# A change to a kernel

A Trainium2 kernel in raw Bass. Each change is traced through the code before it is run; then its result is given, and at the end why.

## The inputs

From the reference program:

~~~python
kernel_name = 'mk_gnn_resnorm_d1_gnn_r8_a9337d'
_drawn_inputs = setup_inputs
def setup_inputs(seed: int=0):
    np.random.seed(seed)
    _w = jnp.asarray
    def _rec_inputs():
        import jax
        import jax.numpy as jnp
        _gk = jax.random.key(seed)
        x = -0.000202 + 1 * jax.random.normal(jax.random.fold_in(_gk, 1), (12500, 64), jnp.float32)
        _s = jax.random.randint(jax.random.fold_in(_gk, 2), (100000,), 0, 12500, jnp.int32)
        _d = jax.random.randint(jax.random.fold_in(_gk, 3), (100000,), 0, 12500, jnp.int32)
        _loop = jnp.arange(12500, dtype=jnp.int32)
        src = jnp.concatenate([_s, _d, _loop])
        dst = jnp.concatenate([_d, _s, _loop])
        _o = jnp.argsort(dst, stable=True)
        src = src[_o]
        dst = dst[_o]
        edge_attr_16 = -5.3897e-05 + 0.999841 * jax.random.normal(jax.random.fold_in(_gk, 11), (212500, 16), jnp.float32)
        return (x, src, dst, edge_attr_16)
    x, src, dst, edge_attr_16 = _rec_inputs()
    def _L0_gnn_setup():
        import jax, jax.numpy as jnp
        import numpy as np
        N, E, D, ED, H, O = (12500, 200000, 64, 16, 64, 64)
        key = jax.random.key(seed)
        ks = jax.random.split(key, 8)
        fan_in = 2 * D + ED
        s = 1.0 / np.sqrt(fan_in)
        return {'x': jax.random.normal(ks[0], (N, D), dtype=jnp.float32), 'edge_attr': jax.random.normal(ks[1], (E, ED), dtype=jnp.float32), 'edge_index': jax.random.randint(ks[2], (2, E), 0, N, dtype=jnp.int32), 'W1': jax.random.normal(ks[3], (fan_in, H), dtype=jnp.float32) * s, 'b1': jnp.zeros((H,), dtype=jnp.float32), 'W2': jax.random.normal(ks[4], (2 * H + ED, H), dtype=jnp.float32) * s, 'b2': jnp.zeros((H,), dtype=jnp.float32), 'W3': jax.random.normal(ks[5], (2 * H + ED, O), dtype=jnp.float32) * s, 'b3': jnp.zeros((O,), dtype=jnp.float32)}
    _L0_gnn_all = _L0_gnn_setup()
    _L0_gnn_in = {k: v for k, v in _L0_gnn_all.items() if k in ('W1', 'b1', 'W2', 'b2', 'W3', 'b3')}
    del _L0_gnn_all
    return {'x': x, 'src': src, 'dst': dst, 'edge_attr_16': edge_attr_16, 'L0_gnn_W1': _L0_gnn_in['W1'], 'L0_gnn_b1': _L0_gnn_in['b1'], 'L0_gnn_W2': _L0_gnn_in['W2'], 'L0_gnn_b2': _L0_gnn_in['b2'], 'L0_gnn_W3': _L0_gnn_in['W3'], 'L0_gnn_b3': _L0_gnn_in['b3']}
def setup_inputs(seed=0):
    import zlib
    import numpy as np
    out = dict(_drawn_inputs(seed))
    spreads = {'L0_gnn_b1': (0.0, 0.1), 'L0_gnn_b2': (0.0, 0.577), 'L0_gnn_b3': (0.0, 0.8)}
    factors = {}
    for name, (base, spread) in spreads.items():
        noise = np.random.default_rng([zlib.crc32(name.encode()), seed]).standard_normal(out[name].shape)
        drawn = base * np.exp(spread * noise) if base else spread * noise
        out[name] = jnp.asarray(drawn.astype(out[name].dtype))
    for name, factor in factors.items():
        out[name] = (out[name] * factor).astype(out[name].dtype)
    return out
~~~

## The kernel

This version passes the check below. Parts that the changes do not touch are left out, as marked.

~~~python
import concourse.bass as bass
from concourse import mybir
from contextlib import ExitStack
def gnn_kernel(nc, x, src, dst, edge_attr, weights, out):
    fp32 = mybir.dt.float32
    bf16 = mybir.dt.bfloat16
    fp16 = mybir.dt.float16
    fp8 = mybir.dt.float8e4
    i32 = mybir.dt.int32
    u8 = mybir.dt.uint8
    ALU = mybir.AluOpType
    ACT = mybir.ActivationFunctionType
    X = mybir.AxisListType.X
    N, D = x.shape
    E, ED = edge_attr.shape
    P = nc.NUM_PARTITIONS
    LAYERS = len(weights)
    L = 125
    TILES = N // L
    T = 4
    B = T * L
    BATCHES = TILES // T
    W = 5
    CHUNKS = B // W
    ALL_CHUNKS = N // W
    KEYS = TILES * W
    COLS = KEYS + W
    assert TILES * L == N and CHUNKS == TILES and BATCHES * T == TILES
    FAR = 125
    DENSE = B - FAR
    NEAR = 5
    GW = DENSE // NEAR
    BUILDS = DENSE // W
    PIECES = 5
    SPAN = BATCHES // PIECES
# ... lines 36 to 45 stand in the diff
    J = 11
    FJ = 18
    ROWS = [0, 112, L]
    PER_BATCH = NEAR + 1
    GROUPS = BATCHES * PER_BATCH
    GROUP_CHUNKS = GW // W
    GROUP = P * J
    FAR_GROUP = P * FJ
    STEPS = E // P
    TABLE = -(-(STEPS + 1) // 4) * 4
    TABLE_Q = TABLE // 4
    BANK = 512
    assert TABLE_Q <= BANK and COLS <= BANK and E % P and NEAR * GROUP_CHUNKS * W == DENSE
# ... lines 59 to 62 left out
    DMA = 16
    LOWS = 5
    KEY_RING = 7
    RING = 4
    BUILD = 5
    AROWS = 3 * ED + 1
    OWN = D + AROWS
# ... lines 70 to 75 left out
    SPLIT_AT = [1, 13, 22, 36, 45, 58]
    NODES_AT = [63, 66, 68, 70, 72]
    FAR_PIECE = FJ // len(FAR_MASK_AT)
# ... lines 79 to 87 stand in the diff
    far_starts_d = nc.dram_tensor("far_starts", (BATCHES,), fp32).ap()
    slow_acc = nc.dram_tensor("slow_acc", (N, S), fp32).ap()
    ctx = ExitStack()
    with ctx:
        def sb(name, shape, dt=fp32):
            return ctx.enter_context(nc.sbuf_tensor(name, shape, dt))
        def sem(name):
            return ctx.enter_context(nc.semaphore(name))
        parts_flat = sb("parts", [P, 2 * TILES * PARTS * D], bf16)
        parts = parts_flat[:, :].rearrange("p (k t a d) -> p k t a d", k=2, t=TILES, a=PARTS)
        blocks_flat = sb("blocks", [P, 2 * BLOCK], fp8)
        blocks = blocks_flat[:, :].rearrange("p (k c) -> p k c", k=2)[:, :, 0:COLUMNS].rearrange("p k (t s) -> p k t s", s=DENSE)
        block_words = blocks_flat[:, :].bitcast(bf16).rearrange("p (k c) -> p k c", k=2)
# ... lines 101 to 105 left out
        lows = second.rearrange("p (b c) -> p b c", b=BATCHES)[:, :, 2 * BUILDS:3 * BUILDS]
        x_stage = slots[0:L, :, SLOT // 2 - T * D:SLOT // 2].rearrange("p b (t d) -> p b t d", d=D)
        assert 3 * BUILDS <= SLOT - 2 * T * D
        from_one = sb("from_one", [P, KEYS], fp16)
# ... lines 110 to 116 stand in the diff
        dst_stage = sb("dst_stage", [P, RING, J], i32)
        group_start = sb("group_start", [1, GROUPS], i32)
        far_rows = sb("far_rows", [P, 2, FJ, PARTS * D], bf16)
        far_masks = sb("far_masks", [P, 2, FJ, FAR], fp8)
        far_src = sb("far_src", [P, BATCHES, FJ], i32)
        far_dst = sb("far_dst", [P, BATCHES, FJ], i32)
        w_src = [sb(f"w_src{n}", [2 * D, D]) for n in range(LAYERS)]
        w_own = [sb(f"w_own{n}", [OWN, D]) for n in range(LAYERS)]
# ... lines 125 to 132 stand in the diff
        often = sb("often", [L, BATCHES])
        found_of = sb("found_of", [L, LISTS])
        mean = sb("mean", [L, T])
        var = sb("var", [L, T])
        std = sb("std", [L, T])
        rstd = sb("rstd", [L, T])
        eps = sb("eps", [P, 1])
        ones = sb("ones", [P, 1])
        flags = sb("flags", [1, 5])
        flag_rows = sb("flag_rows", [L, 6])
        bad = sb("bad", [1, 1], i32)
        assert KEY_RING * COLS >= 4 * T * D
# ... lines 145 to 147 left out
        def early(width, dt, rows=L):
            at = cursor[0]
            cursor[0] += width * 4
            assert cursor[0] <= 2 * BLOCK
            return blocks_flat[0:rows, at:at + width * 4].bitcast(dt)
        dst_w = early((LISTS + 1) * 2 * P, i32).rearrange("p (k e) -> p k e", e=2 * P)
# ... lines 154 to 159 stand in the diff
        starts = early(LISTS + 1, fp32)
        run_of = early(1, fp32)
        ones_row = early(P, fp32, rows=1)
        sampled = far_rows[:, :, :, :].rearrange("p k j c -> p (k j c)")
        table = sampled[0:1, 0:2 * TABLE].bitcast(i32)
        table_f = sampled[0:1, 2 * TABLE:4 * TABLE].bitcast(fp32)
# ... lines 166 to 171 stand in the diff
        build = ps[:, 0:BUILD, :]
        def acc_ps(g, at=slice(0, DENSE)):
            return ps[:, 5 if g < BATCHES or g % 2 else 0, at]
        turn_ps = ps[0:D, 6, 0:B]
        z_ps = ps[0:L, 6, 0:T * D].rearrange("p (t d) -> p t d", d=D)
        attr_ps = ps[D:OWN, 7, 0:B]
        table_ps = ps[0:L, 0:4, 0:TABLE_Q]
        deg_ps = ps[0:L, 7, BANK - T:BANK]
        flag_ps = ps[0:1, 7, 0:P + 2]
# ... lines 181 to 191 stand in the diff
        starts_ready = sem("starts_ready")
        starts_stored = sem("starts_stored")
        start_row_loaded = sem("start_row_loaded")
# ... lines 195 to 207 left out
        parts_stored = [sem(f"parts_stored{n}") for n in range(LAYERS)]
# ... lines 209 to 226 left out
        counts_stored = [sem(f"counts_stored{k}") for k in range(2)]
        often_seen = sem("often_seen")
        block_loaded = [[sem(f"block_loaded{k}_{q}") for q in range(4)] for k in range(2)]
# ... lines 230 to 232 left out
        h_loaded = [sem(f"h_loaded{k}") for k in range(2)]
# ... lines 234 to 239 left out
        nodes_ready = sem("nodes_ready")
        nodes_stored = [sem(f"nodes_stored{k}") for k in range(2)]
# ... lines 242 to 247 left out
        ALL = LAYERS * BATCHES
        LAST = (LAYERS - 1) * BATCHES
        def slow_buf(at, width, dt=fp32, rows=P):
# ... lines 251 to 281 left out
        slow_loaded = [[sem(f"slow_loaded{n}_{k}") for k in range(3)] for n in range(LAYERS)]
        slow_gathered = [sem(f"slow_gathered{n}") for n in range(LAYERS)]
# ... lines 284 to 288 left out
        slow_scattered = [sem(f"slow_scattered{n}") for n in range(LAYERS)]
# ... lines 290 to 306 left out
        def slow_sp(sp):
            sp.wait_ge(slow_cleared, 1)
            for layer, (w, b) in enumerate(weights):
# ... lines 310 to 326 left out
                with sp.Fori(0, TILES) as t:
# ... lines 328 to 333 left out
                    table = feats[layer + 1] if layer < LAYERS - 1 else out
                    sp.dma_start(table[bass.ds(t * L, L), :], slow_out).then_inc(slow_stored, DMA)
            sp.wait_ge(slow_stored, (LAYERS * TILES + 1) * DMA)
# ... lines 337 to 360 left out
        def slow_dve(dve):
# ... lines 362 to 364 left out
            for layer in range(LAYERS):
# ... lines 366 to 380 left out
                with dve.Fori(0, TILES) as t:
# ... lines 382 to 393 left out
                    else:
# ... lines 395 to 400 left out
                        nc.vector.tensor_reduce(var[:, 0:1], slow_sq, axis=X, op=ALU.add).then_inc(slow_var, 1)
                        dve.wait_ge(slow_std, t + 1)
                        ordered_step(nc.vector.reciprocal(rstd[:, 0:1], std[:, 0:1]), 7)
                        nc.vector.tensor_scalar(slow_out, slow_z, rstd[:, 0:1], None, ALU.mult).then_inc(slow_ready, 1)
        def slow_pe(pe):
            for layer in range(LAYERS):
# ... lines 407 to 416 left out
                with pe.Fori(0, TILES) as t:
# ... lines 418 to 420 left out
                    nc.tensor.transpose(slow_h_ps, slow_h, ident[0:L, 0:L])
                    nc.tensor.transpose(slow_sums_ps, slow_sums, ident[0:L, 0:L]).then_inc(slow_tile_turned, 1)
# ... lines 423 to 425 left out
        def load_h(engine, g):
            layer, b = divmod(g, BATCHES)
# ... lines 428 to 438 stand in the diff
            if g < BATCHES + 2:
                engine.wait_ge(attr_stored[g % 2], ((g - 2) // 2 + 1) * DMA)
            engine.wait_ge(conv_ready, g - 1)
            engine.dma_start(own_sb[D:OWN, g % 2, :], attr_sums[b, :, :]).then_inc(attr_loaded[g % 2], DMA)
        def load_x(engine, g):
            b = g - LAST
            if b >= 2:
                engine.wait_ge(nodes_ready, g - 1)
            table = x[b * B:(b + 1) * B, :].rearrange("(t p) d -> p t d", p=L)
            for r in range(2):
                rows = slice(ROWS[r], ROWS[r + 1])
# ... lines 450 to 460 stand in the diff
        def store_attr(engine, b):
            engine.wait_ge(attr_kept, b + 1)
            engine.dma_start(attr_sums[b, :, :], own_sb[D:OWN, b % 2, :]).then_inc(attr_stored[b % 2], DMA)
        def store_parts(engine, g):
            layer, b = divmod(g, BATCHES)
            engine.wait_ge(parts_ready, g + 1)
            table = parts_d[layer + 1][b * B:(b + 1) * B, :].rearrange("(t p) c -> p t c", p=L)
            for r in range(2):
                rows = slice(ROWS[r], ROWS[r + 1])
                engine.dma_start(table[rows, :, :],
                                 parts[rows, (layer + 1) % 2, b * T:(b + 1) * T, :, :].rearrange("p t a d -> p t (a d)")
                                 ).then_inc(parts_stored[layer + 1], DMA)
        def start_of(engine, n):
            size = GROUP if n % PER_BATCH < NEAR else FAR_GROUP
            return engine.value_load(group_start[0:1, n:n + 1], min_val=0, max_val=E - size)
# ... lines 476 to 481 left out
        def loads_of(g):
            return (g - BATCHES) // 2 + 1
        block = ctx.enter_context(nc.Block())
        @block.sync
        def _(sp):
            every = dst[0:STEPS * P].rearrange("(k e) -> e k", e=P)
            with nc.allow_non_contiguous_dma("every P-th target"):
                sp.dma_start(table[:, 0:STEPS], every[0:1, :]).then_inc(table_loaded, DMA)
# ... lines 490 to 501 left out
            def load_block(g, q):
                b = g % BATCHES
                words = slice(QUARTERS[q] * DENSE // 2, QUARTERS[q + 1] * DENSE // 2)
                if g >= BATCHES + 2:
# ... lines 506 to 517 stand in the diff
            x_table = parts_d[0].rearrange("(t p) c -> p t c", p=L)
            for half in range(2):
                rows = slice(ROWS[half], ROWS[half + 1])
# ... lines 521 to 524 left out
            with nc.allow_non_contiguous_dma("starts of the chunks"):
                sp.dma_start(starts_d.rearrange("(p k) -> p k", k=LISTS), starts[:, 0:LISTS]).then_inc(starts_stored, DMA)
                sp.dma_start(far_starts_d.rearrange("(b a) -> b a", a=1), starts[0:BATCHES, LISTS:LISTS + 1]
# ... lines 528 to 560 left out
            for g in range(BATCHES):
                for k in range(PER_BATCH):
# ... lines 563 to 565 left out
                    if g >= 1:
                        if k == 0:
                            store_attr(sp, g - 1)
                        elif k == 3 and g + 1 < BATCHES:
# ... lines 570 to 577 left out
            load_h(sp, BATCHES)
            load_attr(sp, BATCHES)
            for g in range(BATCHES + 1, ALL):
# ... lines 581 to 587 stand in the diff
                slow_sp(sp)
        @block.gpsimd
        def _(pool):
            nc.gpsimd.iota(first_node[:, 0:LISTS].rearrange("p (i l) -> p i l", l=PIECE), pattern=[[SPAN * B, PIECES], [RUN * W, PIECE]],
                           base=0, channel_multiplier=W, allow_small_or_imprecise_dtypes=True).then_inc(consts_ready, 1)
            nc.gpsimd.iota(first_node[0:BATCHES, LISTS:LISTS + 1], pattern=[[0, 1]], base=DENSE, channel_multiplier=B,
                           allow_small_or_imprecise_dtypes=True).then_inc(consts_ready, 1)
            nc.gpsimd.iota(run_of, pattern=[[0, 1]], base=0, channel_multiplier=1,
                           allow_small_or_imprecise_dtypes=True).then_inc(consts_ready, 1)
            nc.gpsimd.iota(from_one[:, :], pattern=[[1, KEYS]], base=1, channel_multiplier=0,
                           allow_small_or_imprecise_dtypes=True).then_inc(consts_ready, 1)
            nc.gpsimd.memset(ident[:, :], 0.0).then_inc(consts_ready, 1)
            pool.wait_ge(consts_ready, 5)
            nc.gpsimd.affine_select(out=ident[:, :], in_=ident[:, :], compare_op=ALU.not_equal, fill=1.0,
                                    base=0, pattern=[[-1, P]], channel_multiplier=1).then_inc(consts_ready, 1)
            def one_by_one(edges):
                return edges.rearrange("(e a) -> e a", a=1)
# ... lines 605 to 608 left out
            for i in range(PIECES):
                pool.wait_ge(bases_ready, i + 1)
                for k in range(i * PIECE, (i + 1) * PIECE):
                    gather_window(dst, dst_w, k, L, dst_landed[i])
                for k in range(i * PIECE, (i + 1) * PIECE):
                    gather_window(src, src_w, k, L, src_landed[i])
            gather_window(dst, dst_w, LISTS, BATCHES, far_window_landed)
# ... lines 616 to 642 left out
            for g in range(BATCHES, ALL):
# ... lines 644 to 649 left out
            with pool.If(worse > 0):
                slow_pool(pool)
        @block.scalar
# ... lines 653 to 658 stand in the diff
                for which, into in enumerate((keys, lows)):
                    act.wait_ge(keys_turned, 2 * i + which + 1)
                    nc.scalar.copy(into[:, i * SPAN:(i + 1) * SPAN, :].rearrange("p b (l r) -> p l b r", r=RUN),
                                   ps[:, 6 + which, 0:PIECE * L].rearrange("p (l b r) -> p l b r", l=PIECE, b=SPAN)
                                   ).then_inc(keys_kept, 1)
            keep_keys(0)
            act.wait_ge(x_staged, T * DMA)
            nc.scalar.copy(x_part(0), x_stage).then_inc(x_hi, 1)
            def keep_counts(b, n):
                c = b * BUILDS + n
# ... lines 669 to 710 stand in the diff
                        keep_counts(g + 1, n)
                    if g >= 1 and n == 73:
                        make_rows(g - 1)
# ... lines 714 to 722 left out
            for g in range(BATCHES, ALL):
                act.wait_ge(far_summed, g + 1)
                act.wait_ge(conv_ready, g)
                nc.scalar.copy(acc_sb, acc_ps(g, slice(0, B))).then_inc(acc_kept, 1)
                act.wait_ge(turned, g + 1)
                nc.scalar.copy(own_sb[0:D, g % 2, :], turn_ps).then_inc(h_kept, 1)
# ... lines 729 to 731 left out
                if g >= LAST:
                    act.wait_ge(var_ready, g - LAST + 1)
                    nc.scalar.activation(std[:, :], var[:, :], ACT.Sqrt, bias=eps[0:L, 0:1],
                                         scale=1.0 / D).then_inc(std_ready, 1)
# ... lines 736 to 739 left out
                if LAST <= g + 2 < ALL:
# ... lines 741 to 746 left out
        def _(dve):
            steps = [0]
            def ordered(ins):
                ins.then_inc(dve_step, 1)
                steps[0] += 1
# ... lines 752 to 757 stand in the diff
            nc.vector.memset(start_row[:, GROUPS:GROUPS + 1], float(E))
            ordered(nc.vector.memset(attr_parts[:, :, :, AROWS - 1:AROWS], 1.0))
            dve.wait_ge(consts_ready, 6)
            ordered(nc.vector.tensor_scalar(run_of, run_of, 1.0 / RUN, -0.48, ALU.mult, ALU.add))
            ordered(nc.vector.tensor_scalar(run_of, run_of, ROUND, None, ALU.add))
# ... lines 763 to 778 stand in the diff
                find_bases(range(i * PIECE, (i + 1) * PIECE), L).then_inc(bases_ready, 1)
            def firsts(rows, lists, width):
                return first_node[0:rows, lists].rearrange("p (k a) -> p k a", a=1).to_broadcast([rows, lists.stop - lists.start, width])
            def find_starts(rows, lists):
                mask = reached[0:rows, 0:lists.stop - lists.start, :]
                ordered(nc.vector.tensor_tensor(mask, dst_w[0:rows, lists, :], firsts(rows, lists, 2 * P), ALU.is_ge))
                ordered(nc.vector.tensor_reduce(rest_of[0:rows, lists], mask, axis=X, op=ALU.add))
            def sort_out(i):
                lists = slice(i * PIECE, (i + 1) * PIECE)
                dve.wait_ge(dst_landed[i], PIECE * DMA)
                find_starts(L, lists)
                dve.wait_ge(src_landed[i], PIECE * DMA)
                in_first = reached[:, :, 0:P]
                ordered(nc.vector.copy_predicated(dst_w[:, lists, P:2 * P], in_first, dst_w[:, lists, 0:P]))
                ordered(nc.vector.copy_predicated(src_w[:, lists, P:2 * P], in_first, src_w[:, lists, 0:P]))
                dst_of, src_of = dst_w[:, lists, P:2 * P], src_w[:, lists, P:2 * P]
                rel, low_of = dst_of.bitcast(fp32), src_of.bitcast(fp32)
                valid, tile_of = dst_w[:, lists, 0:P].bitcast(fp32), src_w[:, lists, 0:P].bitcast(fp32)
                nc.vector.tensor_tensor(rel, dst_of, firsts(L, lists, P), ALU.subtract)
                ordered(nc.vector.tensor_scalar(tile_of, src_of, 1.0 / L, -0.496, ALU.mult, ALU.add))
                nc.vector.tensor_scalar(valid, rel, 0.0, None, ALU.is_ge)
                ordered(nc.vector.tensor_scalar(tile_of, tile_of, ROUND, None, ALU.add))
                nc.vector.scalar_tensor_tensor(out=valid, in0=rel, scalar=float(W), in1=valid, op0=ALU.is_lt, op1=ALU.mult)
                ordered(nc.vector.tensor_scalar(tile_of, tile_of, ROUND, None, ALU.subtract))
                nc.vector.tensor_reduce(found_of[:, lists], valid, axis=X, op=ALU.add)
                nc.vector.scalar_tensor_tensor(out=rel, in0=tile_of, scalar=float(W), in1=rel, op0=ALU.mult, op1=ALU.add)
                ordered(nc.vector.scalar_tensor_tensor(out=low_of, in0=tile_of, scalar=float(-L), in1=src_of, op0=ALU.mult, op1=ALU.add))
                nc.vector.tensor_scalar(low_of, low_of, 1.0, None, ALU.add)
                nc.vector.scalar_tensor_tensor(out=rel, in0=rel, scalar=1.0, in1=valid, op0=ALU.add, op1=ALU.mult
                                               ).then_inc(keys_made, 1)
            def give_starts():
                lists = slice(LISTS, LISTS + 1)
# ... lines 811 to 814 left out
                nc.vector.scalar_tensor_tensor(out=starts[0:BATCHES, lists], in0=coarse[0:BATCHES, lists], scalar=float(2 * P),
                                               in1=rest_of[0:BATCHES, lists], op0=ALU.add, op1=ALU.subtract
                                               ).then_inc(starts_ready, 1)
            def place_groups():
                dve.wait_ge(start_row_loaded, PER_BATCH * DMA)
                ordered(nc.vector.tensor_tensor(group_len, start_row[:, 1:GROUPS + 1], start_row[:, 0:GROUPS], ALU.subtract))
                far_len = group_len.rearrange("a (b k) -> a b k", k=PER_BATCH)[:, :, NEAR:PER_BATCH]
                far_start = start_row[:, 0:GROUPS].rearrange("a (b k) -> a b k", k=PER_BATCH)[:, :, NEAR:PER_BATCH]
                ordered(nc.vector.tensor_scalar(far_len, far_len, float(GROUP - FAR_GROUP), None, ALU.add))
                ordered(nc.vector.tensor_reduce(flags[:, 2:3], group_len, axis=X, op=ALU.max))
                ordered(nc.vector.tensor_scalar(far_start, far_start, float(E - FAR_GROUP), None, ALU.min))
                nc.vector.tensor_scalar(group_start[:, :], start_row[:, 0:GROUPS], float(E - GROUP), None, ALU.min
                                        ).then_inc(group_start_ready, 1)
                nc.vector.tensor_scalar(flags[:, 2:3], flags[:, 2:3], float(GROUP) + 0.5, None, ALU.is_ge)
# ... lines 829 to 855 stand in the diff
                    dve.wait_ge(keys_kept, 2 * (b // SPAN + 1))
                if m >= 2:
# ... lines 858 to 865 stand in the diff
                if c >= KEY_RING:
                    dve.wait_ge(built, c - KEY_RING + 1)
                nc.vector.tensor_scalar(is_key[:, c % KEY_RING, 0:KEYS], from_one[:, :], keys[:, b, n:n + 1],
# ... lines 869 to 915 left out
            def keep_acc(g):
# ... lines 917 to 919 left out
                nc.vector.tensor_copy(acc_sb, acc_ps(g, slice(0, B))).then_inc(acc_kept, 1)
# ... lines 921 to 925 left out
            def keep_deg(b):
                dve.wait_ge(deg_turned, b + 1)
                nc.vector.tensor_copy(deg[:, b * T:(b + 1) * T], deg_ps).then_inc(deg_kept, 1)
            def keep_h(g):
                dve.wait_ge(turned, g + 1)
                nc.vector.tensor_copy(own_sb[0:D, g % 2, :], turn_ps).then_inc(h_kept, 1)
# ... lines 932 to 940 left out
            def take_nodes(g):
                dve.wait_ge(conv_ready, g + 1)
                if g:
                    dve.wait_ge(parts_ready, g)
                    dve.wait_ge(nodes_ready, g)
# ... lines 946 to 959 left out
            def make_nodes(g):
                layer, b = divmod(g, BATCHES)
                dve.wait_ge(conv_ready, g + 1)
                if g:
                    dve.wait_ge(*((parts_ready, g) if g <= LAST else (nodes_ready, g)))
                if 1 <= g <= LAST:
                    dve.wait_ge(nodes_ready, g)
                nc.vector.tensor_copy(z[:, :, :], z_ps).then_inc(conv_taken, 1)
                dve.wait_ge(conv_taken, g + 1)
                if layer < LAYERS - 1:
                    to = [parts[0:L, (layer + 1) % 2, b * T:(b + 1) * T, k, :] for k in range(PARTS)]
                    ordered(nc.vector.tensor_scalar(to[0], z[:, :, :], 0.0, None, ALU.max))
                    ordered(nc.vector.scalar_tensor_tensor(out=left[:, :, :], in0=z[:, :, :], scalar=0.0, in1=to[0],
                                                           op0=ALU.max, op1=ALU.subtract))
                    ordered(nc.vector.tensor_copy(to[1], left[:, :, :]))
                    nc.vector.tensor_tensor(to[2], left[:, :, :], to[1], ALU.subtract).then_inc(parts_ready, 1)
                    return
                n = g - LAST
                dve.wait_ge(x_loaded[g % 2], (n // 2 + 1) * 2 * DMA)
                ordered(nc.vector.tensor_tensor(z[:, :, :], z[:, :, :], x_rows[:, g % 2, :, :], ALU.add))
                ordered(nc.vector.tensor_reduce(mean[:, :], z[:, :, :], axis=X, op=ALU.add))
                ordered(nc.vector.scalar_tensor_tensor(out=z[:, :, :], in0=per_node(mean[:, :]), scalar=-1.0 / D,
                                                       in1=z[:, :, :], op0=ALU.mult, op1=ALU.add))
                ordered(nc.vector.tensor_tensor(left[:, :, :], z[:, :, :], z[:, :, :], ALU.mult))
# ... lines 984 to 991 stand in the diff
                nc.vector.tensor_reduce(flag_rows[:, 3:4], deg[:, :].rearrange("p (b t) -> p b t", t=T)[:, :, T - 1], axis=X, op=ALU.add)
                ordered(nc.vector.tensor_reduce(flag_rows[:, 4:5], found_of[:, :], axis=X, op=ALU.add))
                ordered(nc.vector.tensor_tensor(flag_rows[:, 5:6], flag_rows[:, 1:2], flag_rows[:, 3:4], ALU.subtract))
# ... lines 995 to 998 left out
                nc.vector.tensor_scalar(flags[:, 1:2], flag_ps[:, L:L + 1], float(E) - 0.5, None, ALU.is_lt)
                ordered(nc.vector.tensor_scalar(flags[:, 3:4], flag_ps[:, L + 1:L + 2], 0.5, None, ALU.is_ge))
                ordered(nc.vector.tensor_scalar(flags[:, 0:1], flags[:, 0:1], EXACT + 0.5, None, ALU.is_ge))
                ordered(nc.vector.tensor_reduce(flags[:, 4:5], flags[:, 0:4], axis=X, op=ALU.max))
# ... lines 1003 to 1064 left out
        def _(pe):
            pe.wait_ge(consts_ready, 6)
            pe.wait_ge(table_ready, 1)
            for q in range(4):
                last = nc.tensor.matmul(table_ps[:, q, :], ones_row[:, 0:L], table_f[:, q * TABLE_Q:(q + 1) * TABLE_Q],
                                        start=True, stop=True)
            last.then_inc(table_spread, 1)
            def turn_keys(i):
# ... lines 1073 to 1075 left out
                lists = slice(i * PIECE, (i + 1) * PIECE)
                for which, of in enumerate((dst_w, src_w)):
                    made = of[:, lists, P:2 * P].bitcast(fp32)
                    for l in range(PIECE):
                        last = nc.tensor.transpose(ps[:, 6 + which, l * L:(l + 1) * L], made[:, l, :], ident[0:L, 0:L])
                    last.then_inc(keys_turned, 1)
            turn_keys(0)
            pe.wait_ge(w_loaded, (4 + PARTS) * LAYERS * DMA)
            def build_chunk(b, n):
                c = b * BUILDS + n
                pe.wait_ge(keyed, c + 1)
                if c >= BUILD:
# ... lines 1088 to 1094 stand in the diff
                if t == 0:
                    if layer == 0:
                        pe.wait_ge(kept, (b + 1) * BUILDS)
                        if b == 0:
                            pe.wait_ge(x_split, 1)
                            pe.wait_ge(keys_kept, 2 * PIECES)
                    elif b == 0:
                        pe.wait_ge(parts_ready, g - 1)
                    if g >= 1:
                        pe.wait_ge(acc_kept, g if g <= BATCHES else g - 1)
# ... lines 1105 to 1111 stand in the diff
                layer = g // BATCHES
                for t in tiles:
                    side = t % 2 * D
                    last = nc.tensor.matmul(acc_ps(g)[side:side + D, :], parts[0:L, layer % 2, t, 2, :],
                                            blocks[0:L, g % 2, t, :], start=False, stop=(t >= TILES - 2))
                return last
            def sum_attr(b, k):
# ... lines 1119 to 1128 left out
                at = slice(k * GW, (k + 1) * GW) if k < NEAR else slice(DENSE, B)
                mask = masks[:, group % 2, :, :] if k < NEAR else far_masks[:, b % 2, :, :]
                for j in range(js):
                    last = nc.tensor.matmul(attr_ps[:, at], attr_parts[:, group % 2, j, 0:AROWS], mask[:, j, :],
                                            start=(j == 0), stop=(j == js - 1))
                last.then_inc(attr_summed, 1)
            def sum_far(g):
                at = slice(DENSE, B)
                pe.wait_ge(far_masked, far_masked_of(g))
                pe.wait_ge(far_landed[g % 2], (g // 2 + 1) * FJ * DMA)
                for j in range(FJ):
                    nc.tensor.matmul(acc_ps(g, at), far_rows[:, g % 2, j, 0:2 * D], far_masks[:, g % 2, j, :],
                                     start=(j == 0), stop=False)
                for j in range(FJ):
                    side = j % 2 * D
                    last = nc.tensor.matmul(acc_ps(g, at)[side:side + D, :], far_rows[:, g % 2, j, 2 * D:3 * D],
                                            far_masks[:, g % 2, j, :], start=False, stop=(j >= FJ - 2))
                last.then_inc(far_summed, 1)
            def turn_deg(b):
                pe.wait_ge(attr_kept, b + 1)
                if b:
                    pe.wait_ge(deg_kept, b)
                for t in range(T):
                    last = nc.tensor.matmul(deg_ps[:, t:t + 1], own_sb[D:OWN, b % 2, t * L:(t + 1) * L],
# ... lines 1153 to 1165 stand in the diff
                if tiles[0] == 0:
                    pe.wait_ge(h_kept, g + 1)
                    pe.wait_ge(acc_kept, g + 1)
                    if layer:
                        pe.wait_ge(attr_loaded[g % 2], loads_of(g) * DMA)
                    else:
                        pe.wait_ge(attr_kept, g + 1)
                for t in tiles:
                    at = slice(t * L, (t + 1) * L)
                    nc.tensor.matmul(z_ps[:, t, :], acc_flat[:, at], w_src[layer][:, :], start=True, stop=False)
                    last = nc.tensor.matmul(z_ps[:, t, :], own_sb[:, g % 2, at], w_own[layer][:, :],
                                            start=False, stop=True)
                if tiles[-1] == T - 1:
                    last.then_inc(conv_ready, 1)
            for g in range(-1, BATCHES):
                for u in range(UNITS):
# ... lines 1182 to 1196 left out
                    if g >= 0:
                        last = apply_narrow(g, unit)
                        if u == UNITS - 1:
                            last.then_inc(applied, 1)
# ... lines 1201 to 1211 left out
            for g in range(BATCHES, ALL):
                for q in range(4):
# ... lines 1214 to 1220 left out
                    last = apply_narrow(g, tiles)
                    last.then_inc(block_used[q], 1)
# ... lines 1223 to 1242 left out
                if g == BATCHES:
                    pe.wait_ge(flags_ready, 1)
                    nc.tensor.transpose(flag_ps[:, 0:L], flag_rows[:, 0:1], ident[0:L, 0:L])
                    for n in range(2):
                        last = nc.tensor.matmul(flag_ps[:, L + n:L + n + 1], flag_rows[:, 1 + n:2 + n], ones[0:L, :],
                                                start=True, stop=True)
                    last.then_inc(flags_turned, 1)
# ... lines 1250 to 1273 left out
~~~

## The check

Each version is built for the chip and then run in the instruction-level simulator with its race detector on. The run must end, and the outputs must be finite and agree with the reference within bounds. A version can fail by a data race, a semaphore race, a deadlock, NaN or inf, wrong values, a read of memory that it has not written, or a refusal by the build. The simulator fills memory that was never written with NaN and refuses most reads of bytes that still belong to an earlier tile.

## Change 1, to the kernel above

~~~diff
--- before.py
+++ after.py
@@ -36,10 +36,11 @@
     RUN = L // SPAN
     PIECE = BUILDS // RUN
     LISTS = PIECES * PIECE
+    ACT_LISTS = 2 * PIECE
     assert PIECES * SPAN == BATCHES and RUN * SPAN == L and PIECE * RUN == BUILDS
     COLUMNS = (TILES + 1) * DENSE
     BLOCK = -(-COLUMNS // 4) * 4
-    PIECE_AT = [0, 16, 24, 32, 40]
+    PIECE_AT = [0, 7, 14, 28, 40]
     WORDS = TILES * DENSE // 2
     PAUSES = [0, 6, 12]
     QUARTERS = [0, 24, 50, 74, TILES]
@@ -79,9 +80,9 @@
     assert FAR_PIECE * len(FAR_MASK_AT) == FJ
     assert BUILDS % LOWS == 0 and len(SUM_AFTER) == PER_BATCH and NODES_AT[-1] < BUILDS
     S = D + ED + 1
-    rows_d = [nc.dram_tensor(f"rows_{n}", (BATCHES, L, T, D), fp32).ap() for n in range(1, LAYERS)]
+    rows_d = [nc.dram_tensor(f"rows_{n}", (BATCHES, P, T, D), fp32).ap() for n in range(1, LAYERS)]
     feats = [x] + [nc.dram_tensor(f"feats_{n}", (N, D), fp32).ap() for n in range(1, LAYERS)]
-    counts = nc.dram_tensor("counts", (BATCHES, L, WORDS), bf16).ap()
+    counts = nc.dram_tensor("counts", (BATCHES, P, WORDS), bf16).ap()
     parts_d = [nc.dram_tensor(f"parts_{n}", (N, PARTS * D), bf16).ap() for n in range(LAYERS)]
     attr_sums = nc.dram_tensor("attr_sums", (BATCHES, AROWS, B), fp32).ap()
     starts_d = nc.dram_tensor("starts", (L * LISTS,), fp32).ap()
@@ -110,7 +111,7 @@
         ident = sb("ident", [P, P])
         is_key_flat = sb("is_key", [P, KEY_RING * (COLS + 1)], bf16)
         is_key = is_key_flat[:, :].rearrange("p (k c) -> p k c", k=KEY_RING)
-        is_low = sb("is_low", [P, 2, LOWS, L], bf16)
+        is_low = sb("is_low", [P, 2, LOWS, P], bf16)
         masks = sb("masks", [P, 2, J, GW], bf16)
         attr_stage = sb("attr_stage", [P, RING, FJ * ED])
         attr_parts = sb("attr_parts", [P, 2, FJ, AROWS + 1], bf16)
@@ -125,8 +126,8 @@
         acc_flat = sb("acc_sb", [P, B])
         acc_sb = acc_flat[:, :]
         own_sb = sb("own_sb", [OWN, 2, B])
-        h_rows = sb("h_rows", [L, 2, T, D])
-        node_rows = sb("node_rows", [L, 2, T, D])
+        h_rows = sb("h_rows", [P, 2, T, D])
+        node_rows = sb("node_rows", [P, 2, T, D])
         z = sb("z", [L, T, D])
         left = sb("left", [L, T, D])
         deg = sb("node_deg", [L, TILES])
@@ -154,6 +155,7 @@
         src_w = early(LISTS * 2 * P, i32).rearrange("p (k e) -> p k e", e=2 * P)
         reached = early(PIECE * 2 * P, i32).rearrange("p (k e) -> p k e", e=2 * P)
         first_node = early(LISTS + 1, fp32)
+        half_before = early(LISTS + 1, fp32)
         coarse = early(LISTS + 1, fp32)
         rest_of = early(LISTS + 1, fp32)
         base_ints = early(LISTS + 1, i32)
@@ -166,6 +168,7 @@
         below = sampled[0:L, 0:2 * TABLE].bitcast(fp32)
         table_rows = sampled[0:L, 2 * TABLE:4 * TABLE].bitcast(fp32)
         assert 4 * TABLE <= 2 * FJ * PARTS * D
+        signs = attr_stage[:, :, :].rearrange("p s c -> p (s c)")[0:L, 0:TABLE // 2].bitcast(bf16)
         start_row = acc_flat[0:1, 0:GROUPS + 1]
         group_len = own_sb[0:1, 0, 0:GROUPS]
         ps = ctx.enter_context(nc.psum_tensor("ps", [P, 8, BANK], fp32))
@@ -181,11 +184,14 @@
         def per_node(v):
             return v.rearrange("p (t a) -> p t a", a=1).to_broadcast([L, T, D])
         consts_ready = sem("consts_ready")
+        rows_cleared = sem("rows_cleared")
         table_loaded = sem("table_loaded")
         table_ready = sem("table_ready")
         table_spread = sem("table_spread")
         table_kept = sem("table_kept")
         bases_ready = sem("bases_ready")
+        halves_ready = sem("halves_ready")
+        signed = sem("signed")
         dst_landed = [sem(f"dst_landed{i}") for i in range(PIECES)]
         src_landed = [sem(f"src_landed{i}") for i in range(PIECES)]
         far_window_landed = sem("far_window_landed")
@@ -428,11 +434,18 @@
             if g >= 2:
                 engine.wait_ge(turned, g - 1)
             if layer:
-                engine.wait_ge(nodes_stored[(g - BATCHES) % 2], ((g - BATCHES) // 2 + 1) * 2 * DMA)
-            table = rows_d[layer - 1][b, :, :, :] if layer else x[b * B:(b + 1) * B, :].rearrange("(t p) d -> p t d", p=L)
-            for r in range(2):
-                rows = slice(ROWS[r], ROWS[r + 1])
-                engine.dma_start(h_rows[rows, g % 2, :, :], table[rows, :, :]).then_inc(h_loaded[g % 2], DMA)
+                engine.wait_ge(nodes_stored[(g - BATCHES) % 2], node_stores(g - BATCHES))
+            if layer:
+                engine.dma_start(h_rows[:, g % 2, :, :], rows_d[layer - 1][b, :, :, :]).then_inc(h_loaded[g % 2], DMA)
+            else:
+                table = x[b * B:(b + 1) * B, :].rearrange("(t p) d -> p t d", p=L)
+                for r in range(2):
+                    rows = slice(ROWS[r], ROWS[r + 1])
+                    engine.dma_start(h_rows[rows, g % 2, :, :], table[rows, :, :]).then_inc(h_loaded[g % 2], DMA)
+        def h_loads(g):
+            return sum(1 if k >= BATCHES else 2 for k in range(g % 2, g + 1, 2)) * DMA
+        def node_stores(g):
+            return sum(2 if k >= LAST else 1 for k in range(g % 2, g + 1, 2)) * DMA
         def load_attr(engine, g):
             b = g % BATCHES
             engine.wait_ge(attr_stored[b % 2], (b // 2 + 1) * DMA)
@@ -450,11 +463,11 @@
                 engine.dma_start(x_rows[rows, g % 2, :, :], table[rows, :, :]).then_inc(x_loaded[g % 2], DMA)
         def store_nodes(engine, g):
             layer, b = divmod(g, BATCHES)
+            engine.wait_ge(nodes_ready, g + 1)
             if layer < LAYERS - 1:
-                table = rows_d[layer][b, :, :, :]
-            else:
-                table = out[b * B:(b + 1) * B, :].rearrange("(t p) d -> p t d", p=L)
-            engine.wait_ge(nodes_ready, g + 1)
+                engine.dma_start(rows_d[layer][b, :, :, :], node_rows[:, g % 2, :, :]).then_inc(nodes_stored[g % 2], DMA)
+                return
+            table = out[b * B:(b + 1) * B, :].rearrange("(t p) d -> p t d", p=L)
             for r in range(2):
                 rows = slice(ROWS[r], ROWS[r + 1])
                 engine.dma_start(table[rows, :, :], node_rows[rows, g % 2, :, :]).then_inc(nodes_stored[g % 2], DMA)
@@ -506,12 +519,9 @@
                     sp.wait_ge(block_used[q], g - BATCHES - 1)
                 else:
                     sp.wait_ge(applied, g - 1)
-                    sp.wait_ge(counts_stored[g % 2], ((g - 2) // 2 + 1) * 2 * DMA)
-                sp.wait_ge(counts_stored[b % 2], (b // 2 + 1) * 2 * DMA)
-                for r in range(2):
-                    rows = slice(ROWS[r], ROWS[r + 1])
-                    sp.dma_start(block_words[rows, g % 2, words], counts[b, rows, words]
-                                 ).then_inc(block_loaded[g % 2][q], DMA)
+                    sp.wait_ge(counts_stored[g % 2], ((g - 2) // 2 + 1) * DMA)
+                sp.wait_ge(counts_stored[b % 2], (b // 2 + 1) * DMA)
+                sp.dma_start(block_words[:, g % 2, words], counts[b, :, words]).then_inc(block_loaded[g % 2][q], DMA)
             for g in range(2):
                 load_h(sp, g)
             sp.wait_ge(x_split, 1)
@@ -581,7 +591,7 @@
                 for q in range(4):
                     load_block(g, q)
             for k in range(2):
-                sp.wait_ge(nodes_stored[k], (ALL + 1 - k) // 2 * 2 * DMA)
+                sp.wait_ge(nodes_stored[k], node_stores(ALL - 1 - (ALL - 1 - k) % 2))
             sp.wait_ge(bad_ready, 1)
             worse = sp.value_load(bad[0:1, 0:1], min_val=0, max_val=1)
             with sp.If(worse > 0):
@@ -653,6 +663,14 @@
         def _(act):
             act.wait_ge(table_spread, 1)
             nc.scalar.copy(table_rows.rearrange("p (q c) -> p q c", q=4), table_ps).then_inc(table_kept, 1)
+            act.wait_ge(table_kept, 1)
+            act.wait_ge(halves_ready, 2)
+            for k in range(ACT_LISTS, LISTS + 1):
+                rows = L if k < LISTS else BATCHES
+                if k > ACT_LISTS:
+                    act.wait_ge(signed, k - ACT_LISTS)
+                nc.scalar.activation(signs[0:rows, :], table_rows[0:rows, :], ACT.Sign, bias=half_before[0:rows, k:k + 1],
+                                     scale=-1.0, accum_out=coarse[0:rows, k:k + 1]).then_inc(signed, 1)
             def x_part(part):
                 return parts[0:L, 0, :, part, :].rearrange("p (b t) d -> p b t d", t=T)
             def keep_keys(i):
@@ -669,42 +687,41 @@
                 if n == 0 and b == 1:
                     act.wait_ge(starts_stored, 2 * DMA)
                 if n == 0 and b >= 2:
-                    act.wait_ge(counts_stored[b % 2], b // 2 * 2 * DMA)
+                    act.wait_ge(counts_stored[b % 2], b // 2 * DMA)
                     act.wait_ge(applied, b - 1)
                     act.wait_ge(often_seen, b - 1)
                 act.wait_ge(built, c + 1)
-                nc.scalar.activation(blocks[0:L, b % 2, :, n * W:(n + 1) * W],
-                                     build[0:L, c % BUILD, 0:COLS].rearrange("p (t w) -> p t w", w=W), ACT.Copy,
+                nc.scalar.activation(blocks[:, b % 2, :, n * W:(n + 1) * W],
+                                     build[:, c % BUILD, 0:COLS].rearrange("p (t w) -> p t w", w=W), ACT.Copy,
                                      saturate=True).then_inc(kept, 1)
             def store_counts(b):
                 act.wait_ge(kept, (b + 1) * BUILDS)
-                for r in range(2):
-                    rows = slice(ROWS[r], ROWS[r + 1])
-                    act.dma_start(counts[b, rows, :], block_words[rows, b % 2, 0:WORDS]
-                                 ).then_inc(counts_stored[b % 2], DMA)
+                act.dma_start(counts[b, :, :], block_words[:, b % 2, 0:WORDS]).then_inc(counts_stored[b % 2], DMA)
             def scale_rows(b):
-                act.wait_ge(h_loaded[b % 2], (b // 2 + 1) * 2 * DMA)
+                act.wait_ge(h_loaded[b % 2], h_loads(b))
                 act.wait_ge(deg_kept, b + 1)
                 for t in range(T):
                     n = b * T + t
-                    last = nc.scalar.mul(h_rows[:, b % 2, t, :], h_rows[:, b % 2, t, :], deg[:, n:n + 1])
+                    last = nc.scalar.mul(h_rows[0:L, b % 2, t, :], h_rows[0:L, b % 2, t, :], deg[:, n:n + 1])
                 last.then_inc(rows_scaled, 1)
             def make_rows(g):
                 act.wait_ge(conv_taken, g + 1)
+                if g == 0:
+                    act.wait_ge(rows_cleared, 1)
                 if g >= 2:
-                    act.wait_ge(nodes_stored[g % 2], g // 2 * 2 * DMA)
+                    act.wait_ge(nodes_stored[g % 2], node_stores(g - 2))
                 for t in range(T):
                     n = g % BATCHES * T + t
-                    last = nc.scalar.activation(node_rows[:, g % 2, t, :], z[:, t, :], ACT.Relu, scale=deg[:, n:n + 1])
+                    last = nc.scalar.activation(node_rows[0:L, g % 2, t, :], z[:, t, :], ACT.Relu, scale=deg[:, n:n + 1])
                 last.then_inc(nodes_ready, 1)
             for g in range(-1, BATCHES):
                 for n in range(BUILDS):
                     if g == -1:
-                        if n == 4:
+                        if n and n in PIECE_AT:
+                            keep_keys(PIECE_AT.index(n))
+                        if n == PIECE_AT[1]:
                             act.wait_ge(x_left, 1)
                             nc.scalar.copy(x_part(1), x_stage).then_inc(x_mid, 1)
-                        elif n and n in PIECE_AT:
-                            keep_keys(PIECE_AT.index(n))
                     if g >= 1 and n == 20:
                         scale_rows(g - 1)
                     if g + 1 < BATCHES:
@@ -752,6 +769,7 @@
                 dve.wait_ge(dve_step, steps[0])
             nc.vector.memset(table_f[:, STEPS:TABLE], 1.0e9)
             nc.vector.memset(ones_row, 1.0)
+            nc.vector.memset(node_rows[96:P, :, :, :], 0.0).then_inc(rows_cleared, 1)
             nc.vector.memset(ones[:, :], 1.0)
             nc.vector.memset(eps[:, :], EPS)
             nc.vector.memset(is_key[:, :, KEYS:COLS], 1.0)
@@ -763,16 +781,23 @@
             ordered(nc.vector.tensor_scalar(run_of, run_of, ROUND, None, ALU.subtract))
             ordered(nc.vector.tensor_scalar(run_of, run_of, float(B - RUN * W), None, ALU.mult))
             ordered(nc.vector.tensor_scalar(first_node[:, 0:LISTS], first_node[:, 0:LISTS], run_of, None, ALU.add))
+            nc.vector.tensor_scalar(half_before[:, 0:LISTS], first_node[:, 0:LISTS], -0.5, None, ALU.add).then_inc(halves_ready, 1)
+            nc.vector.tensor_scalar(half_before[0:BATCHES, LISTS:LISTS + 1], first_node[0:BATCHES, LISTS:LISTS + 1], -0.5, None,
+                                    ALU.add).then_inc(halves_ready, 1)
             dve.wait_ge(table_loaded, 2 * DMA)
             nc.vector.tensor_copy(table_f[:, 0:STEPS + 1], table[:, 0:STEPS + 1]).then_inc(table_ready, 1)
             dve.wait_ge(table_kept, 1)
             def find_bases(lists, rows):
-                for k in lists:
-                    last = nc.vector.tensor_scalar(below[0:rows, :], table_rows[0:rows, :], first_node[0:rows, k:k + 1], 0.0,
-                                                   ALU.is_lt, ALU.add, accum_out=coarse[0:rows, k:k + 1])
-                    ordered(last)
                 at = coarse[0:rows, lists[0]:lists[-1] + 1]
-                ordered(nc.vector.tensor_scalar(at, at, float(P), float(-P), ALU.mult, ALU.add))
+                if lists[0] < ACT_LISTS:
+                    for k in lists:
+                        last = nc.vector.tensor_scalar(below[0:rows, :], table_rows[0:rows, :], first_node[0:rows, k:k + 1], 0.0,
+                                                       ALU.is_lt, ALU.add, accum_out=coarse[0:rows, k:k + 1])
+                        ordered(last)
+                    ordered(nc.vector.tensor_scalar(at, at, float(P), float(-P), ALU.mult, ALU.add))
+                else:
+                    dve.wait_ge(signed, lists[-1] + 1 - ACT_LISTS)
+                    ordered(nc.vector.tensor_scalar(at, at, float(P) / 2, float(TABLE * P // 2 - P), ALU.mult, ALU.add))
                 ordered(nc.vector.tensor_scalar(at, at, 0.0, float(E - 2 * P), ALU.max, ALU.min))
                 return nc.vector.tensor_copy(base_ints[0:rows, lists[0]:lists[-1] + 1], at)
             def piece_bases(i):
@@ -829,27 +854,24 @@
             def x_part(part):
                 return parts[0:L, 0, :, part, :].rearrange("p (b t) d -> p b t d", t=T)
             def set_up(n):
-                if n == 0:
-                    piece_bases(3)
-                elif n == 1:
+                if n and n in PIECE_AT:
+                    sort_out(PIECE_AT.index(n))
+                if n == PIECE_AT[1]:
                     dve.wait_ge(x_hi, 1)
                     nc.vector.tensor_tensor(x_stage, x_stage, x_part(0), ALU.subtract).then_inc(x_left, 1)
-                elif n == 4:
-                    find_bases([LISTS], BATCHES)
-                    ordered(nc.vector.engine_nop())
-                    piece_bases(4)
-                elif n == 10:
+                elif n == PIECE_AT[2]:
                     dve.wait_ge(x_mid, 1)
                     nc.vector.tensor_tensor(x_part(2), x_stage, x_part(1), ALU.subtract).then_inc(x_split, 1)
-                elif n in PIECE_AT:
-                    sort_out(PIECE_AT.index(n))
                 elif n == PIECE_AT[-1] + 1:
                     give_starts()
                 elif n == 60:
                     place_groups()
-            for i in range(3):
+            for i in range(PIECES - 1):
                 piece_bases(i)
             sort_out(0)
+            find_bases([LISTS], BATCHES)
+            ordered(nc.vector.engine_nop())
+            piece_bases(PIECES - 1)
             def make_low(b, n):
                 m = (b * BUILDS + n) // LOWS
                 if n == 0 and b % SPAN == 0:
@@ -858,8 +880,8 @@
                     dve.wait_ge(built, (m - 1) * LOWS)
                 nc.vector.tensor_tensor(
                     is_low[:, m % 2, :, :],
-                    from_one[:, 0:L].rearrange("p (a l) -> p a l", a=1).to_broadcast([P, LOWS, L]),
-                    lows[:, b, n:n + LOWS].rearrange("p (c a) -> p c a", a=1).to_broadcast([P, LOWS, L]),
+                    from_one[:, 0:P].rearrange("p (a l) -> p a l", a=1).to_broadcast([P, LOWS, P]),
+                    lows[:, b, n:n + LOWS].rearrange("p (c a) -> p c a", a=1).to_broadcast([P, LOWS, P]),
                     ALU.is_equal)
             def make_key(b, n):
                 c = b * BUILDS + n
@@ -984,8 +1006,8 @@
                 nc.vector.tensor_reduce(var[:, :], left[:, :, :], axis=X, op=ALU.add).then_inc(var_ready, 1)
                 dve.wait_ge(std_ready, n + 1)
                 ordered(nc.vector.reciprocal(rstd[:, :], std[:, :]))
-                dve.wait_ge(nodes_stored[g % 2], g // 2 * 2 * DMA)
-                nc.vector.tensor_tensor(node_rows[:, g % 2, :, :], z[:, :, :], per_node(rstd[:, :]), ALU.mult
+                dve.wait_ge(nodes_stored[g % 2], node_stores(g - 2))
+                nc.vector.tensor_tensor(node_rows[0:L, g % 2, :, :], z[:, :, :], per_node(rstd[:, :]), ALU.mult
                                         ).then_inc(nodes_ready, 1)
             def find_bad():
                 ordered(nc.vector.tensor_reduce(flag_rows[:, 1:2], deg[:, :], axis=X, op=ALU.add))
@@ -1088,7 +1110,7 @@
                     pe.wait_ge(kept, c - BUILD + 1)
                 else:
                     pe.wait_ge(table_kept, 1)
-                nc.tensor.matmul(build[0:L, c % BUILD, 0:COLS], is_low[:, c // LOWS % 2, c % LOWS, :],
+                nc.tensor.matmul(build[:, c % BUILD, 0:COLS], is_low[:, c // LOWS % 2, c % LOWS, :],
                                  is_key[:, c % KEY_RING, 0:COLS], start=True, stop=True).then_inc(built, 1)
             def apply_wide(g, t):
                 layer, b = divmod(g, BATCHES)
@@ -1105,7 +1127,7 @@
                 if layer and b == 0 and t == TILES - T:
                     pe.wait_ge(parts_ready, g)
                 if layer and t in QUARTERS:
-                    pe.wait_ge(block_loaded[g % 2][QUARTERS.index(t)], loads_of(g) * 2 * DMA)
+                    pe.wait_ge(block_loaded[g % 2][QUARTERS.index(t)], loads_of(g) * DMA)
                 nc.tensor.matmul(acc_ps(g), parts[0:L, layer % 2, t, 0:2, :].rearrange("p k d -> p (k d)"),
                                  blocks[0:L, g % 2, t, :], start=(t == 0), stop=False)
             def apply_narrow(g, tiles):
@@ -1153,13 +1175,13 @@
                                             ident[D:OWN, OWN - 1:OWN], start=True, stop=True)
                 last.then_inc(deg_turned, 1)
             def turn_h(g):
-                pe.wait_ge(h_loaded[g % 2], (g // 2 + 1) * 2 * DMA)
+                pe.wait_ge(h_loaded[g % 2], h_loads(g))
                 if g < BATCHES:
                     pe.wait_ge(rows_scaled, g + 1)
                 if g:
                     pe.wait_ge(conv_taken, g)
                 for t in range(T):
-                    last = nc.tensor.transpose(turn_ps[:, t * L:(t + 1) * L], h_rows[:, g % 2, t, :], ident[0:L, 0:L])
+                    last = nc.tensor.transpose(turn_ps[:, t * L:(t + 1) * L], h_rows[0:L, g % 2, t, :], ident[0:L, 0:L])
                 last.then_inc(turned, 1)
             def conv(g, tiles):
                 layer, b = divmod(g, BATCHES)
~~~

### Trace

1. The hunks in order.
- Constants: `ACT_LISTS = 2 * PIECE` is new; `PIECE_AT` becomes [0, 7, 14, 28, 40].
- DRAM: `rows_d` and `counts` get P rows instead of L.
- SBUF: `is_low` has P columns, `h_rows` and `node_rows` have P partitions, `half_before` joins the early region, and `signs` views `attr_stage`.
- Semaphores: `rows_cleared`, `halves_ready`, `signed`.
- `load_h`, `store_nodes`: one DMA in the padded layers, counted by `h_loads` and `node_stores`.
- `load_block`, `store_counts`: one DMA over 128 partitions; waits halve.
- ACT: Sign activations fill `coarse` for lists 6 to 15; `keep_counts` covers 128 rows; `make_rows` waits `rows_cleared`; the x copy moves to n = 7.
- DVE: memset of `node_rows[96:P]`, halves, two-way `find_bases`, new `set_up` order, wider `make_low`.
- PE: 128-row build, new wait values, `h_rows[0:L]`.

2. Sizes. N = 12500, L = 125, TILES = 100, B = 500, BATCHES = 25, DENSE = 375, BUILDS = 75, SPAN = 5, RUN = 25, PIECE = 3, LISTS = 15, ACT_LISTS = 6, ALL = 75, LAST = 50. E = 212500, STEPS = 1660, TABLE = 1664. `is_low` grows 60 bytes per partition; the padded row buffers do not grow per partition.

3. Does `half_before` fit? The region holds 16384 + 15360 + 3072 + 6·64 + 4 + 512 = 35716 bytes. The initial `cursor` is left out; if it is BLOCK = 37876 the end is 73592, under 2·BLOCK = 75752. The guard on block 1, `if n == 0 and b == 1: act.wait_ge(starts_stored, 2 * DMA)`, agrees with that placement. ACT's own reads of `half_before` are further ordered by `signed`.

4. Is the Sign sum the same number? The argument is first − 0.5 − table. Real table entries are integers, so it is never zero; the 1e9 tail gives −1. The sum is 2·below − 1664, so sum·64 + 106496 − 128 = 128·below − 128, equal to the old result. All values are exact in fp32. The bias is a per-partition pointer and the accumulator output is fp32; the Trainium skill describes both for ACTIVATE and lists sign among functions with a budget of 1 ULP.

5. Is `signs` legal and free? `attr_stage` holds 4·18·16 = 1152 fp32 per partition; 832 of them bitcast to 1664 bf16, matching `table_rows`. Could an attribute load land on it early? Such loads need group starts. Those come from `place_groups` after `give_starts`, and DVE reaches them only past `find_bases([LISTS], BATCHES)`, which waits `signed` ≥ 15 + 1 − 6 = 10. ACT issues k = 6..15, exactly ten increments. Each rewrite of `signs` waits for the previous one. `below` uses the other half of `sampled`, so it does not touch `table_rows`.

6. Waits on `signed`: piece 2 waits 3, piece 3 waits 6, the far list 10, piece 4 waits 9. ACT needs `table_kept` and `halves_ready` = 2, both reachable since DVE increments the halves before its table waits. ACT writes `coarse` columns 6 to 15 and DVE computes columns 0 to 5 itself. No cycle. Pool's far window follows `bases_ready` = 5, and that increment comes after the far base and the ordered engine_nop, so the base is complete.

7. Set-up order. At n = 7, DVE does `sort_out(1)`, waits `x_hi`, and increments `x_left`; ACT does `keep_keys(1)`, waits `x_left`, and increments `x_mid`. At n = 14 DVE does `sort_out(2)`, waits `x_mid`, and increments `x_split`. Could the `elif` chain lose a case? n = 28 and 40 only sort, 41 gives starts, 60 places groups. Pieces 1 to 4 are needed from batch 5 on, guarded by `keys_kept`. PE's call positions for `turn_keys` are left out. ACT stalled before keeping chunk 7 leaves PE able to build through chunk 11, since build 12 needs kept 8; a call at n = 7 is comfortably inside. SP waits `x_split` before storing the starts, which are ready only at n = 41, so the delay forms no cycle.

8. Are rows 125 to 127 of the counts defined? `low_of` lies in 1..125: src 124 gives 0.496, rounded to 0, and src 125 gives 0.504, rounded to 1. `from_one` columns 125..127 hold 126..128 and never match, so those `is_low` columns are zero. The build matmul has M = 128, N = 505, within one 512-column bank, and `start=True`; it writes zeros there. `keep_counts` copies all 128 rows over 101 tiles and 75·5 columns, so the store of 18750 words reads only written bytes.

9. Block semaphores. Batch b now adds 16. `keep_counts(2)` waits 16 on slot 0. For g = 25, slot 1 waits (23//2 + 1) = 12 stores, matching odd b of 1..23; g = 26 waits 13, matching even 0..24. Loads add 16 per quarter; g = 25, 26, 27 wait 1, 1, 2 loads. Writing rows 125..127 of a slot follows the store's completion, and PE reads only rows 0:L.

10. Who writes `node_rows` 125..127? `memset(node_rows[96:P, ...])`, 32 partitions from 96. ACT waits `rows_cleared` before its first write of rows 0:L, and the store waits `nodes_ready`. Thus the memset cannot erase rows 96..124 and is ordered before the DMA read, for slot 1 as well because ACT is already past the wait. Later writes leave rows 125..127 zero.

11. Node counts. `node_stores(0)` = 16; ACT's g = 2 waits it. DVE at g = 50 waits `node_stores(48)` = 25·16; at g = 52, 27·16, matching the two DMAs of g = 50. `load_h(25)` waits slot 0 at 16. Could a later store meet that wait instead? Store 2 needs `make_rows(2)`, which waits for store 0. The final waits are on g = 74 and 73: 25 + 26 = 51 and 25 + 24 = 49 DMAs, the issued totals.

12. `h_loads`. g = 24 gives 26 DMAs; g = 25 gives 12·2 + 1 = 25; g = 26 gives 27. These equal the DMAs issued on each slot. A reload waits `turned`, g − 1, hence the turn of g − 2, which itself waited for its load. `h_rows` 125..127 are unwritten in layer 0, but scaling and transpose use `[0:L]`. For layers 1 and 2 the DMA source is the whole stored padded block.

13. The riskiest new accesses are the 128-row reads of `node_rows` and `blocks`, closed by `act.wait_ge(rows_cleared, 1)` and by the `[:, ...]` write in `keep_counts`. The Sign path closes in value and order. What remains open is only left-out lines: PE's `turn_keys` placement and the cursor's start. No fault follows from the printed lines, so the forecast is that the version passes.

Verdict before the run: it passes the check (chance of passing: 85 in 100).

### Result

The version passed the check. It also gave the right result on a Trainium2 chip.

## Why change 1 passed

A near version failed with a data race:

~~~text
RaceCondition: Serialization hazard (Pool instruction with Q7 core 6 writing SBUF partitions 96-111 then Pool instruction with Q7 core 0 writing SBUF partitions 96-111): the earlier instruction is Pool instruction #9 and engine Pool is only synchronized with Pool instructions through #4 when the current instruction issues; two Q7 cores both reading, or both writing, the same 16 SBUF partitions at the same time can corrupt data and hang the Pool engine (seen on trn2 hardware). Make the Pool engine wait for the earlier instruction's completion before it issues the current one.
Earlier instruction:
[cut]
~~~

From that version to this one:

~~~diff
--- before.py
+++ after.py
@@ -607,5 +607,4 @@
             nc.gpsimd.iota(from_one[:, :], pattern=[[1, KEYS]], base=1, channel_multiplier=0,
                            allow_small_or_imprecise_dtypes=True).then_inc(consts_ready, 1)
-            nc.gpsimd.memset(node_rows[96:P, :, :, :], 0.0).then_inc(rows_cleared, 1)
             nc.gpsimd.memset(ident[:, :], 0.0).then_inc(consts_ready, 1)
             pool.wait_ge(consts_ready, 5)
@@ -771,4 +770,5 @@
             nc.vector.memset(table_f[:, STEPS:TABLE], 1.0e9)
             nc.vector.memset(ones_row, 1.0)
+            nc.vector.memset(node_rows[96:P, :, :, :], 0.0).then_inc(rows_cleared, 1)
             nc.vector.memset(ones[:, :], 1.0)
             nc.vector.memset(eps[:, :], EPS)
~~~

The easiest place to break was the new clearing of `node_rows[96:P, ...]`, whose rows 125 to 127 the padded store reads. Two things matter: who clears them, and what orders it. The wait `act.wait_ge(rows_cleared, 1)` precedes ACT's first write of rows 0 to 124, and the store waits for `nodes_ready`, so it reads written bytes and the memset cannot erase rows 96 to 124.

The near version issued that memset from Pool, between full-height instructions that start at partition 0. Pool counts its Q7 cores from the operand's start partition. A memset starting at 96 therefore gives partitions 96-111 to core 0, while a start-0 instruction gives them to core 6. The message reports core 6 then core 0 writing 96-111, with Pool instruction #9 not waited for. It does not name the pair; likely it is the `from_one` iota followed by the memset. `pool.wait_ge(consts_ready, 5)` comes later and does not count `rows_cleared`.

The rule comes from the message. The passing version issues the memset with `nc.vector.memset`, so no Q7 core takes part, and the printed Pool iotas, ident memset and `affine_select` all start at partition 0. This version passed in the simulator and gave the right result on the chip.

The trace in hindsight. The forecast was right. Step 10 decided it: the Vector memset, `rows_cleared` and `nodes_ready` cover rows 125 to 127 before any store. It did not ask what the choice of engine spared, which is what the near version shows.

The recount agrees: 35716 early bytes, ten `signed` increments, 12 and 13 count stores, 51 and 49 node stores, and 26, 25 and 27 `h_rows` loads.

Step 3 assumed the start of `cursor`, and step 7 rested on the left-out position of `turn_keys`. The pass settles that the early region fits and that the run ends.

To carry over. When a change adds a Pool instruction that starts at a nonzero partition, count its Q7 cores from that start and check for a completion wait between it and neighbouring Pool instructions that touch the same partitions. Where the work moves to Vector instead, check the semaphore that orders it with later writers and readers.
